# A change to a kernel

A Trainium2 kernel in raw Bass. Each change is traced through the code before it is run; then its result is given, and at the end why.

## The inputs

From the reference program:

~~~python
kernel_name = 'mk_flamingo_gated_d1_seqx_r4_3f2243'
~~~

The reference program's inputs, by name, type and shape:

~~~text
x: float32 [8, 112, 512]
ctx_2048: float32 [8, 375, 512]
g_xattn: float32 [1]
g_ffn: float32 [1]
L0_xattn_ln_w: float32 [512]
L0_xattn_ln_b: float32 [512]
L0_xattn_wq: float32 [2048, 512]
L0_xattn_wq_scale: float32 []
L0_xattn_q_in_scale: float32 [512]
L0_xattn_wqx: float32 [2048, 512]
L0_xattn_wqx_scale: float32 []
L0_xattn_qx_in_scale: float32 [512]
L0_xattn_wk: float32 [1024, 512]
L0_xattn_wk_scale: float32 []
L0_xattn_k_in_scale: float32 [512]
L0_xattn_wv: float32 [1024, 512]
L0_xattn_wv_scale: float32 []
L0_xattn_v_in_scale: float32 [512]
L0_xattn_w_kv_x: float32 [2048, 512]
L0_xattn_qln_w: float32 [128]
L0_xattn_qln_b: float32 [128]
L0_xattn_kln_w: float32 [128]
L0_xattn_kln_b: float32 [128]
L0_xattn_qxln_w: float32 [128]
L0_xattn_qxln_b: float32 [128]
L0_xattn_kxln_w: float32 [128]
L0_xattn_kxln_b: float32 [128]
L0_xattn_wproj: float32 [512, 4096]
L0_xattn_proj_w_scale: float32 []
L0_xattn_proj_in_scale: float32 []
L0_xattn_proj_smooth: float32 [4096]
L0_ffn_Wr: float32 [512, 8]
L0_ffn_Wg: float32 [8, 512, 512]
L0_ffn_Wu: float32 [8, 512, 512]
L0_ffn_Wd: float32 [8, 512, 512]
~~~

## The kernel

This version passes the check below. Parts that the changes do not touch are left out, as marked.

~~~python
from contextlib import ExitStack
import concourse.bass as bass
from concourse import mybir
F32 = mybir.dt.float32
F32R = mybir.dt.float32r
BF16 = mybir.dt.bfloat16
U16 = mybir.dt.uint16
U32 = mybir.dt.uint32
ALU = mybir.AluOpType
ACT = mybir.ActivationFunctionType
AX = mybir.AxisListType.X
P = 128
B, T, D = 8, 112, 512
TC, NC = 375, 3
CT = TC // NC
KB = D // P
NH, G, HD = 16, 8, 128
HPG = NH // G
GP = 4
HP = NH // GP
NT = B * T
EX, FF = 8, 512
FB = FF // P
HALF = NT // 2
TJ = NT // P
# ... lines 26 to 29 left out
FP8_MAX = 448.0
TINY, UP = (127 - 6) << 7, (4 << 7) + (1 << 6)
CQ, CQX, CK, CKX, CVX, CV = 0, 512, 1024, 1280, 1536, 1792
WC = 2048
USED = ((CQ, CQX), (CQX, CK), (CK, CKX), (CV, WC), (CKX, CV))
# ... lines 35 to 39 left out
def transformer_block(nc, x, ctxT, vecs, scalars, smooth, w_in, wproj, Wr, Wg, Wu, Wd, out):
    catd = nc.dram_tensor("cat_scratch", (GP * B, P, 8 * T), BF16)
    cat_w = catd.ap() if hasattr(catd, "ap") else catd
    normed = nc.dram_tensor("normed_rows", (NT, D), F32).ap()
    with ExitStack() as top:
        def sb(ctx, name, shape, dt=F32):
            return ctx.enter_context(nc.sbuf_tensor(name, shape, dt))
        def ps(ctx, name, shape, dt=F32):
            return ctx.enter_context(nc.psum_tensor(name, shape, dt))
        def sem(ctx, name):
            return ctx.enter_context(nc.semaphore(name))
        vec = sb(top, "vec", [P, NV])
        scal = sb(top, "scal", [P, 8])
        gate = sb(top, "gate", [P, 2])
        proj_scale = sb(top, "proj_scale", [P, 1])
        ident = sb(top, "ident", [P, P])
        mhalf = sb(top, "mhalf", [P, 16])
        epst = sb(top, "epst", [P, 16])
        shared = sb(top, "shared", [P, KB * WC])
# ... lines 59 to 64 stand in the diff
            wsc = sb(c, "wsc", [P, 4, KB])
# ... lines 66 to 75 stand in the diff
        self.raw = shared[:, :].rearrange("p (k n) -> p k n", k=KB)
        self.mean = sb(c, "w_mean", [P, KB, LNC // HD])
        self.in_done = [sem(c, f"w_in_done{k}") for k in range(KB)]
        self.seen = sem(c, "w_seen")
        self.sum = sem(c, "w_sum")
        self.mu = sem(c, "w_mu")
        self.cen = sem(c, "w_cen")
    def fetch(self, sp, g, k):
        sp.dma_start(self.raw[:, k, :], self.w_in[g, :, k, :]).then_inc(self.in_done[k], 16)
    def means(self, v, g, k):
        mean = self.mean[:, bass.ds(k, 1), :].rearrange("p a b -> p (a b)")
        v.wait_ge(self.in_done[k], 16 * (g + 2))
        v.wait_ge(self.cen, 4 * g + k + 1)
        v.sem_inc(self.seen, 1)
# ... lines 90 to 94 left out
    def centre(self, act, g, k, part):
        if part == 0:
# ... lines 97 to 99 left out
        for h in range(4 * part, 4 * part + 4):
            cols = self.raw[:, block_k, h * HD:(h + 1) * HD].rearrange("p a b -> p (a b)")
            mean = self.mean[:, block_k, h:h + 1].rearrange("p a b -> p (a b)")
            if h < CKX // HD:
                n = 0 if h < CQX // HD else 1 if h < CK // HD else 2
# ... lines 105 to 107 left out
        if part == 2:
            cols = self.raw[:, block_k, CV:WC].rearrange("p a b -> p (a b)")
            act.activation(cols, cols, ACT.Copy, scale=self.wsc[:, 3, block_k]).then_inc(self.cen, 1)
class SplitWeights:
# ... lines 112 to 122 left out
    def slot(self, half, e, n):
        at = (e + 1) % 2 * KB
        return flat(half[n][:, at:at + KB, :])
    def low(self, v, e, n):
        v.wait_ge(self.h_done[n], e + 1)
        v.tensor_tensor(self.slot(self.lo, e, n), flat(self.raw[n][:, :, :]),
                        self.slot(self.hi, e, n).bitcast(F32), ALU.subtract).then_inc(self.l_done[n], 1)
class Results:
    def __init__(self, c, sb, sem, catd):
        self.catd = catd
        self.held = sb(c, "results", [P, 4 * 8 * T], BF16)
# ... lines 134 to 147 left out
    def rounded(self, v, t):
# ... lines 149 to 153 left out
        v.tensor_tensor(self.cat[:, :], y[:, :], self.e[:, :], ALU.subtract).then_inc(self.ct_done, 1)
# ... lines 155 to 157 left out
def normed_rows(shared):
    return shared[:, KB * WC - TJ * D:].rearrange("p (j d) -> p j d", j=TJ)
def normed_channels(shared):
    return shared[:, 0:KB * NT].rearrange("p (k n) -> p k n", k=KB)
def flat(ap):
    return ap.rearrange("p a b -> p (a b)")
def cat_tile(shared):
    return shared[:, 4 * D:4 * D + B * 4 * T].bitcast(BF16).rearrange("p (b n) -> p b n", b=B)
def lin(pos):
    return B * pos[0] + pos[1]
def before(pos):
    g, u = pos
    return (g, u - 1) if u > 0 else (g - 1, B - 1)
def tile_before(pos):
    g, u = pos
    return (g, u - 1) if u > 0 else (g - 1, TJ - 1)
def has_tile(pos):
    return pos[1] < TJ
def turn_of(pos, j):
    return (j + 3) % 6 if pos == FIRST else j
def pj_no(pos, j):
    return PJ0 + 46 * pos[0] + 6 * pos[1] + turn_of(pos, j) + 1 - (0 if has_tile(pos) else 2)
def st_no(pos, j):
    return ST0 + 45 * pos[0] + 6 * pos[1] + turn_of(pos, j) + 1 - (0 if has_tile(pos) else 3)
def rd_no(pos, j):
    return 3 * TJ * pos[0] + 3 * pos[1] + j + 1
def tr_no(pos, n):
    return TR0 + 77 * pos[0] + 10 * pos[1] + n + 1 - (0 if has_tile(pos) else 3)
# ... lines 186 to 194 stand in the diff
    smg = sb(c, "smg", [P, 8])
    c_raw = sb(c, "c_raw", [P, NC, KB, CT])
    c_hi = sb(c, "c_hi", [P, NC, KB, CT], F32R)
    c_lo = sb(c, "c_lo", [P, NC, KB, CT], F32R)
    xqs = sb(c, "xqs", [P, 4, KB, P], F32R)
    nq = sb(c, "nq", [P, 512])
    nqx = sb(c, "nqx", [P, 512])
    nk = sb(c, "nk", [P, 256])
    nkx = sb(c, "nkx", [P, NC, 256])
    val = sb(c, "val", [P, 2, 256])
    sq = sb(c, "sq", [P, 2, 512])
    sqx = sb(c, "sqx", [P, 2 * HD], BF16)
    re = sb(c, "re", [P, 4, 2, P], BF16)
# ... lines 208 to 214 left out
    smr = sb(c, "smr", [P, GP, 8])
# ... lines 216 to 218 left out
    valx = work[:, at:at + 2 * NC * 256].rearrange("p (a k n) -> p a k n", a=2, k=NC)
    at += 2 * NC * 256
    pcrossT = work[:, at:at + NC * HP * T].rearrange("p (k h t) -> p k h t", k=NC, h=HP)
    xs = work[:, 0:TJ * D].rearrange("p (j d) -> p j d", j=TJ)
    ss = sb(c, "ss", [P, 16])
    va = sb(c, "va", [P, 16])
    rs = sb(c, "rs", [P, 16])
    qT = sb(c, "qT", [P, 2, HP, T])
    qxT = sb(c, "qxT", [P, 2, HP, T])
    kT = sb(c, "kT", [P, 2, 2, T])
    kxT = sb(c, "kxT", [P, 2, TC])
    nmax = sb(c, "nmax", [P, 8])
    lsum = sb(c, "lsum", [P, 8])
# ... lines 232 to 238 stand in the diff
    p_cross = bank[:, 5:7, :]
    p_out = bank[:, 7, :]
    pt = bank[:, :, :].rearrange("p (k a) n -> p k (a n)", k=KB)
    vec_in = sem(c, "vec_in")
    x_in = [sem(c, f"x_in{j}") for j in range(TJ)]
    const_done = sem(c, "const_done")
    pool_self = sem(c, "pool_self")
    bn_done = sem(c, "bn_done0")
    ag_done = sem(c, "ag_done0")
    stat_done = sem(c, "stat_done")
    rstd_pow = sem(c, "rstd_pow0")
    rstd_done = sem(c, "rstd_done")
    normed = sem(c, "normed")
# ... lines 252 to 265 left out
    pj_rdy = sem(c, "pj_rdy")
    pj_done = sem(c, "pj_done")
    rd_done = sem(c, "rd_done")
    va_done = sem(c, "va_done")
    rs_done = sem(c, "rs_done")
    ln_done = sem(c, "ln_done")
    tr_rdy = sem(c, "tr_rdy")
    t_done = sem(c, "t_done")
    pt_done = sem(c, "pt_done")
    ss_rdy = sem(c, "ss_rdy")
    ms_done = sem(c, "ms_done")
    es_done = sem(c, "es_done")
    ns_done = sem(c, "ns_done")
    sx_rdy = sem(c, "sx_rdy")
    mx_done = sem(c, "mx_done")
# ... lines 281 to 286 stand in the diff
    def passes(eng, step):
        step(FIRST, None, 0, "first", None)
        for gp in range(GP - 1):
            for u in range(1, B):
                k = u - 2 if 2 <= u < 2 + KB else None
                step((gp, u), (gp, u - 1), gp + 1, {TJ - 1: "queries", B - 1: "keys"}.get(u), k)
            step((gp + 1, 0), (gp, B - 1), gp + 1, "new", None)
# ... lines 294 to 299 stand in the diff
        return p_self if g == 1 and t[1] >= B - 2 and (t[1] < B - 1 or t[0] == GP - 1) else p_out
    def own_columns(eng, k):
        eng.wait_ge(weights.mu, k + 1)
        for n, (lo, hi) in enumerate(USED[:3]):
            heads = w_raw[:, k, lo:hi].rearrange("p (h d) -> p h d", d=HD)
            mean = weights.mean[:, k, lo // HD:hi // HD].unsqueeze(2).to_broadcast([P, (hi - lo) // HD, HD])
            eng.scalar_tensor_tensor(out=heads, in0=heads, scalar=weights.wsc[:, n, k:k + 1], in1=mean,
                                     op0=ALU.mult, op1=ALU.add)
        cols = w_raw[:, k, CV:WC]
        eng.tensor_scalar(cols, cols, weights.wsc[:, 3, k:k + 1], None, ALU.mult).then_inc(w_cen, 1)
    def split_low(eng, n):
        lo, hi = USED[n]
        return eng.tensor_tensor(w_lo[:, :, lo:hi], w_raw[:, :, lo:hi], w_hi[:, :, lo:hi].bitcast(F32), ALU.subtract)
    @block.sync
    def _(sp):
        def load_w(gp):
# ... lines 316 to 318 left out
            for k in range(KB):
                weights.fetch(sp, gp, k)
# ... lines 321 to 332 left out
        sp.dma_start(w_raw[:, :, CKX:CV], weights.w_in[0, :, :, CKX:CV]).then_inc(wx_in, 16)
        for k in range(NC):
            load_c(0, 0, k)
        for k in range(KB):
            sp.dma_start(w_raw[:, k, 0:CKX], weights.w_in[0, :, k, 0:CKX]).then_inc(weights.in_done[k], 16)
            sp.dma_start(w_raw[:, k, CV:WC], weights.w_in[0, :, k, CV:WC]).then_inc(weights.in_done[k], 16)
        for gp in range(GP):
            s0 = gp * B
            for b in range(2):
                for k in range(NC if s0 + b > 0 else 0):
                    load_c(s0 + b, b, k)
                if gp > 0:
                    results.store(sp, s0 + b - 2)
            if gp + 1 < GP:
                load_w(gp + 1)
            else:
                for n in range(len(USED)):
                    sp.wait_ge(wl_done[n], GP)
                    sp.wait_ge(wh_done[n], GP)
                for n in range(4):
                    sp.dma_start(shared[:, n * D:(n + 1) * D], wproj[0, n]).then_inc(wp_load[n], 16)
                sp.wait_ge(cat_out, 16 * (B + 1))
                sp.dma_start(cat_tile(shared), catd[0:B].rearrange("b p n -> p b n")
                             ).then_inc(cat_load[0], 16)
            with sp.Fori(2, B) as b:
                for k in range(NC):
                    load_c(s0 + b, b, k)
                results.store(sp, s0 + b - 2)
    @block.gpsimd
    def _(pool):
        pool.sem_inc(cl_done, 3)
        pool.memset(ident[:, :], 0.0).then_inc(pool_self, 1)
        pool.memset(mhalf[:, :], -0.5).then_inc(pool_self, 1)
        pool.memset(epst[:, :], EPS).then_inc(pool_self, 1)
        pool.wait_ge(pool_self, 3)
        pool.affine_select(out=ident[:, :], in_=ident[:, :], compare_op=ALU.not_equal, fill=1.0,
                           base=0, pattern=[[-1, P]], channel_multiplier=1).then_inc(const_done, 1)
        for j in range(TJ):
            one = slice(j, j + 1)
            pool.wait_ge(stat_done, j + 1)
            pool.tensor_tensor(root[:, one], mv[:, j, 1:2], mhalf[:, 0:1], ALU.pow).then_inc(rstd_pow, 1)
# ... lines 374 to 377 left out
        def rstd(s, j):
# ... lines 379 to 381 left out
            else:
                pool.wait_ge(pj_done, pj_no(s, j))
            pool.tensor_tensor(va[0:rows, lo:hi], ss[0:rows, lo:hi], epst[0:rows, lo:hi],
# ... lines 385 to 388 left out
            elif s is not FIRST:
                pool.wait_ge(ln_done, st_no(tile_before(s), j))
            pool.tensor_tensor(rs[0:rows, lo:hi], va[0:rows, lo:hi], mhalf[0:rows, lo:hi],
                               ALU.pow).then_inc(rs_done, 1)
        def c_low(s, k):
            pool.wait_ge(ch_done, 3 * (lin(s) + 1) + k + 1)
            pool.wait_ge(pj_rdy, pj_no(before(s), 3 + k))
            pool.tensor_tensor(flat(c_lo[:, k, :, :]), flat(c_raw[:, k, :, :]),
                               flat(c_hi[:, k, :, :]).bitcast(F32), ALU.subtract).then_inc(cl_done, 1)
        def step(s, t, g, change, k):
            if s is None:
# ... lines 400 to 405 left out
            elif has_tile(s):
# ... lines 407 to 411 left out
                if s[1] == TJ - 1:
                    c_low((s[0], B - 1), 0)
# ... lines 414 to 422 left out
    def _(act):
        act.sem_inc(weights.cen, 4)
        act.sem_inc(ch_done, 3)
        act.sem_inc(pj_done, PJ0)
# ... lines 427 to 429 left out
        def w_high(g, n, change):
            if change != "first":
                u, j = ((TJ - 1, 0), (TJ - 1, 1), (TJ - 1, 2), (B - 1, 2), (B - 1, 5))[n]
                act.wait_ge(pj_rdy, pj_no((g - 1, u), j))
# ... lines 434 to 438 left out
            act.activation(w_hi[:, :, lo:hi], w_raw[:, :, lo:hi], ACT.Copy).then_inc(wh_done[n], 1)
        def c_high(s, k):
            act.wait_ge(c_in_done[k], 16 * (lin(s) + 1))
            act.wait_ge(pj_rdy, pj_no(before(s), 3 + k))
            act.activation(flat(c_hi[:, k, :, :]), flat(c_raw[:, k, :, :]), ACT.Copy).then_inc(ch_done, 1)
        def squares(s, j, n):
# ... lines 445 to 450 left out
            act.activation(sq[:, j % 2, 0:n], p_proj[:, j % 2, 0:n], ACT.Square,
                           scale=float(HD) ** -0.5).then_inc(pj_done, 1)
        def summed_squares(s, j):
            act.wait_ge(va_done, st_no(before(s), j))
            act.wait_ge(pj_done, pj_no(s, j) - 1)
            rows, lo, hi = STAT[j]
            kept = sqx if j >= 3 else sq[:, j % 2, :]
            for h in range(hi - lo):
                part = slice(h * HD, (h + 1) * HD)
                last = act.activation(kept[0:rows, part], p_proj[0:rows, j % 2, part], ACT.Square,
                                      scale=float(HD) ** -0.5, accum_out=ss[0:rows, lo + h:lo + h + 1])
            last.then_inc(pj_done, 1)
        def take(s, j):
            bank, par = p_proj[:, j % 2, :], s[1] % 2
            act.wait_ge(pj_rdy, pj_no(s, j))
            if j >= 3:
                act.wait_ge(tr_rdy, tr_no(before(s), 4))
            elif has_tile(s) and s is not FIRST:
                act.wait_ge(tr_rdy, tr_no(tile_before(s), j))
            if j < 2:
                act.activation((nq, nqx)[j][:, :], bank, ACT.Copy)
                squares(s, j, 512)
            elif j == 2:
                act.wait_ge(ou_rdy, 2 * lin(s))
                own = act.activation(val[0:T, par, :], bank[0:T, 256:512], ACT.Copy)
                if has_tile(s):
                    act.activation(nk[:, :], bank[:, 0:256], ACT.Copy)
                    squares(s, j, 256)
                else:
                    own.then_inc(pj_done, 1)
            else:
                act.activation(nkx[0:CT, j - 3, :], bank[0:CT, 0:256], ACT.Copy)
                act.activation(valx[0:CT, par, j - 3, :], bank[0:CT, 256:512], ACT.Copy)
# ... lines 484 to 517 left out
        def scaled_inputs(k):
            for n in range(4):
                last = act.activation(xq[:, n, k, :], pt[:, k, 0:NT], ACT.Identity, bias=xof[:, n, k:k + 1],
                                      scale=xsc[:, n, k:k + 1])
            last.then_inc(y_done, 1)
        def last_step(s, t, g, change):
            turned(t, 0)
            turned(t, 1)
            take(s, 2)
            turned(t, 2)
            c_high(s, 1)
            if change == "keys": w_high(g, 2, change)
            turned(t, 3)
            exp_self(t)
            exp_cross(t, 0)
            exp_cross(t, 1)
            c_high(s, 2)
            turned(t, 4)
            take(s, 3)
            if change == "keys": w_high(g, 3, change)
            take(s, 4)
# ... lines 539 to 544 stand in the diff
            if A and not has_tile(s):
                return last_step(s, t, g, change)
            if change == "new": w_high(g, 4, change)
            if Qt: turned(t, 0)
            if A: take(s, 0)
            if Qt: turned(t, 1)
            if Qt: turned(t, 2)
            if A: c_high(s, 0)
            if Q: turned(t, 3)
            if not A and Q: turned(t, 4)
            if A: take(s, 1)
            if A: c_high(s, 1)
            if Q: exp_self(t)
            if Q: exp_cross(t, 0)
# ... lines 559 to 565 left out
            if k is not None: weights.centre(act, g, k, 0)
            if change == "queries": w_high(g, 0, change)
            if A: take(s, 4)
            if k is not None: weights.centre(act, g, k, 1)
            if k is not None: weights.centre(act, g, k, 2)
            if change == "queries": w_high(g, 1, change)
            if A and s[1] == TJ - 1: c_high((s[0], B - 1), 0)
# ... lines 573 to 592 left out
        act.activation(gate[:, :], scal[:, S_GX:S_GF + 1], ACT.Tanh).then_inc(scal_done, 1)
        for j in range(TJ):
            act.wait_ge(rstd_done, j + 1)
            act.activation(xs[:, j, :], xs[:, j, :], ACT.Identity, bias=shift[:, j:j + 1],
                           scale=root[:, j:j + 1]).then_inc(normed, 1)
# ... lines 598 to 600 left out
    def _(pe):
        pe.sem_inc(pj_rdy, PJ0)
# ... lines 603 to 606 left out
        def of_tokens(out, n, rows, lo, w, g, *blocks):
            if g is not None:
                for block in blocks: pe.wait_ge(wh_done[block], g + 1)
            for i in range(2 * KB):
                k = i % KB
                if g is not None and i == KB:
                    for block in blocks: pe.wait_ge(wl_done[block], g + 1)
                m = pe.matmul(out, xqs[:, n, k, 0:rows], (w_hi, w_lo)[i // KB][:, k, lo:lo + w],
                              start=(i == 0), stop=(i == 2 * KB - 1))
            return m
        def project(s, j, g=None):
            pe.wait_ge(pj_done, pj_no(s, j) - (1 if j == 0 and s == (0, 1) else 2))
            bank = p_proj[:, j % 2, :]
# ... lines 620 to 623 left out
            if j < 2:
                m = of_tokens(bank, j, P, (CQ, CQX)[j], 512, g, j)
            elif j == 2:
                if has_tile(s):
                    of_tokens(bank[:, 0:256], 2, P, CK, 256, g, 2)
                m = of_tokens(bank[0:T, 256:512], 3, T, CV, 256, g, 3)
            else:
                ch = j - 3
                if g is not None and ch == 0: pe.wait_ge(wh_done[4], g + 1)
                pe.wait_ge(ch_done, 3 * (lin(s) + 1) + ch + 1)
                for i in range(3 * KB):
                    k = i % KB
                    a, w = ((c_hi, w_hi), (c_lo, w_hi), (c_hi, w_lo))[i // KB]
                    if i == KB: pe.wait_ge(cl_done, 3 * (lin(s) + 1) + ch + 1)
                    if i == 2 * KB and g is not None and ch == 0: pe.wait_ge(wl_done[4], g + 1)
                    m = pe.matmul(bank[0:CT, :], a[:, ch, k, :], w[:, k, CKX:CV],
                                  start=(i == 0), stop=(i == 3 * KB - 1))
            m.then_inc(pj_rdy, 1)
# ... lines 642 to 652 left out
        def turn(t, n):
            pe.wait_ge(ln_done, st_no(t, (0, 1, 2, 5, 5)[n]))
            bank_free(t, n)
            if n < 3:
                src = (nq, nqx, nk)[n]
                for h in range((4, 4, 2)[n]):
                    m = pe.transpose(turn_bank(n)[:, h * P:(h + 1) * P], src[:, h * P:(h + 1) * P], ident[:, :])
            else:
                for k in range(NC):
                    m = pe.transpose(turn_bank(n)[:, k * CT:(k + 1) * CT],
                                     nkx[0:CT, k, (n - 3) * P:(n - 2) * P], ident[0:CT, 0:CT])
# ... lines 664 to 678 left out
        def turn_self(t):
            pe.wait_ge(ns_done, lin(t) + 2)
            for h in range(HP):
                m = pe.transpose(p_self[0:T, h * T:(h + 1) * T], pself[0:T, h, :], ident[0:T, 0:T])
            m.then_inc(tr_rdy, 1)
        def turn_cross(t, h):
            pe.wait_ge(nx_done, 4 * (lin(t) + 1) + h + 1)
            bank_free(t, 6 + h)
            for k in range(NC):
                m = pe.transpose(p_tr[0:CT, 1 - h % 2, k * T:(k + 1) * T], pcross[0:T, h, k * CT:(k + 1) * CT],
                                 ident[0:T, 0:T])
            m.then_inc(tr_rdy, 1)
        def outputs(t, g):
            par = t[1] % 2
            pe.wait_ge(pt_done, 5 * (lin(t) + 1) + (3, 5)[g])
            pe.wait_ge(pj_done, pj_no(t, 2 if t == FIRST else 5))
            out = out_bank(t, g)
            if out is p_out:
                pe.wait_ge(ya_done, 2 * (lin(t) + 1) + g)
            else:
                pe.wait_ge(pt_done, 5 * (lin(t) + 1) + 1)
            pe.matmul(out[:, 0:HPG * T], val[0:T, par, g * P:(g + 1) * P],
                      flat(pselfT[0:T, HPG * g:HPG * (g + 1), :]), start=True, stop=True)
            for k in range(NC):
                m = pe.matmul(out[:, HPG * T:2 * HPG * T], valx[0:CT, par, k, g * P:(g + 1) * P],
# ... lines 704 to 709 stand in the diff
            project(s, 2)
            turn(t, 2)
            project(s, 3)
            turn(t, 3)
            score_self(t)
            score_cross(t, 0)
            score_cross(t, 1)
            turn(t, 4)
            project(s, 4)
            turn_self(t)
            turn_cross(t, 0)
            score_cross(t, 2)
            turn_cross(t, 1)
# ... lines 723 to 728 left out
        def step(s, t, g, change, k):
            A, Q = s is not None, t is not None
# ... lines 731 to 737 left out
            if change != "new":
                g = None
            if A: project(s, 0, g)
            if Qt: turn(t, 0)
            if Qt: turn(t, 1)
            if A: project(s, 1, g)
            if Qt: turn(t, 2)
            if Q: turn(t, 3)
            if not A: turn(t, 4)
            if not A: score_self(t)
            if A: project(s, 2, g)
            if A and Q: score_self(t)
            if Q: score_cross(t, 0)
# ... lines 751 to 756 stand in the diff
            if Q: turn_cross(t, 1)
# ... lines 758 to 767 stand in the diff
            for k in range(KB):
                m = pe.transpose(pt[:, k, j * P:(j + 1) * P], xs[:, j, k * P:(k + 1) * P], ident[:, :])
            m.then_inc(tr_done, 1)
        passes(pe, step)
    @block.vector
    def _(v):
        v.sem_inc(ln_done, ST0)
        v.sem_inc(pt_done, 5)
        v.sem_inc(ms_done, 1)
        v.sem_inc(ns_done, 1)
        v.sem_inc(mx_done, 4)
        v.sem_inc(nx_done, 4)
        v.sem_inc(ya_done, 2)
        CH = 3
        def smooth_of(g):
            v.wait_ge(ya_done, 2 * B * g + 2)
            v.tensor_copy(smg[:, :], smi[:, bass.ds(g, 1), :].rearrange("p a b -> p (a b)"))
# ... lines 785 to 787 left out
        def w_low_half(g, n, half):
            v.wait_ge(wh_done[n], g + 1)
            (lo, hi), ks = USED[n], slice(2 * half, 2 * half + 2)
            last = v.tensor_tensor(w_lo[:, ks, lo:hi], w_raw[:, ks, lo:hi], w_hi[:, ks, lo:hi].bitcast(F32),
                                   ALU.subtract)
            if half == 1:
# ... lines 794 to 816 left out
        def other_columns():
            heads = w_raw[:, :, CKX:CKX + 2 * HD].rearrange("p k (h d) -> p k h d", d=HD)
            mean = weights.mean[:, :, CKX // HD:CKX // HD + 2]
# ... lines 820 to 823 left out
        def scales_of_weights():
            wsc, wmul = weights.wsc, weights.wmul
# ... lines 826 to 829 left out
            for n, (lo, hi) in enumerate(((0, 4), (4, 8), (8, 10))):
# ... lines 831 to 833 left out
        def constants():
            link(v.reciprocal(smi[:, :, :], smr[:, :, :]))
# ... lines 836 to 838 left out
            link(v.tensor_tensor(proj_scale[:, :], scal[:, S_PIN:S_PIN + 1], scal[:, S_PW:S_PW + 1], ALU.mult))
            v.wait_ge(scal_done, 1)
            link(v.tensor_tensor(proj_scale[:, :], proj_scale[:, :], gate[:, 0:1], ALU.mult))
        def own_means(k):
            mean = weights.mean[:, k, 0:CKX // HD]
            v.wait_ge(weights.in_done[k], 32)
            v.tensor_reduce(mean, w_raw[:, k, 0:CKX].rearrange("p (h d) -> p h d", d=HD),
                            AX, ALU.add).then_inc(weights.sum, 1)
            v.wait_ge(weights.sum, k + 1)
            v.tensor_tensor(mean, mean, weights.wmul[:, k, 0:CKX // HD], ALU.mult).then_inc(weights.mu, 1)
        def rounding(u, half, first, last):
            y = xq[:, :, 2 * half:2 * half + 2, u * P:(u + 1) * P]
            e = re[:, :, :, :]
            v.wait_ge(y_done, 2 * half + 2)
            for n in range(first, last + 1):
                v.wait_ge(rq, 8 * u + 4 * half + n)
# ... lines 855 to 858 left out
                else:
                    ins = v.tensor_tensor(y, y, e, (ALU.add, ALU.subtract)[n - 2])
                ins.then_inc(rq, 1)
        def inputs(s):
# ... lines 863 to 865 left out
            v.wait_ge(pj_rdy, pj_no(before(s), 2))
            if has_tile(s):
                for n in range(3):
                    v.tensor_scalar(xqs[:, n, :, :], xq[:, n, :, u * P:(u + 1) * P], FP8_MAX, -FP8_MAX,
                                    ALU.min, ALU.max)
            v.tensor_scalar(xqs[:, 3, :, 0:T], xq[:, 3, :, u * T:(u + 1) * T], FP8_MAX, -FP8_MAX,
                            ALU.min, ALU.max).then_inc(xqs_done, 1)
        def sums(s, j):
            rows, lo, hi = STAT[j]
            v.wait_ge(pj_done, pj_no(s, j))
            if s is not FIRST:
# ... lines 877 to 911 left out
        def take_self(t):
            v.wait_ge(tr_rdy, tr_no(t, 5))
            v.wait_ge(ou_rdy, 2 * lin(t) + 2)
            v.tensor_copy(flat(pselfT[0:T, :, :]), p_self[0:T, 0:HP * T]).then_inc(pt_done, 1)
        def take_cross(t, h):
            v.wait_ge(tr_rdy, tr_no(t, 6 + h))
            v.wait_ge(ou_rdy, 2 * lin(t) + 2)
            v.tensor_copy(pcrossT[0:CT, :, h, :],
                          p_tr[0:CT, 1 - h % 2, 0:NC * T].rearrange("p (k t) -> p k t", k=NC)).then_inc(pt_done, 1)
        def smoothed(t, g):
            v.wait_ge(ou_rdy, 2 * (lin(t) + 1) + g + 1)
            if lin(t) > 1:
                v.wait_ge(results.ct_done, lin(t) - 1)
            v.tensor_tensor(results.y[lin(t) % 2][:, g * 4 * T:(g + 1) * 4 * T].rearrange("p (a t) -> p a t", t=T),
# ... lines 926 to 931 stand in the diff
            max_cross(t, 0)
            max_cross(t, 1)
            if change == "keys": results.rounded(v, lin(before(t)))
            norm_self(t)
            norm_cross(t, 0)
            norm_cross(t, 1)
            take_self(t)
            take_cross(t, 0)
            max_cross(t, 2)
            take_cross(t, 1)
            max_cross(t, 3)
            scale(s, 3)
            norm_cross(t, 2)
            norm_cross(t, 3)
# ... lines 946 to 951 stand in the diff
                w_low_half(g, 1, 1)
                smoothed(t, 1)
                scale(s, 5)
                w_low(g, 2)
# ... lines 956 to 962 stand in the diff
                return last_step(s, t, g, change)
            spread = s is not None and s[0] == 0 and 1 <= s[1] < TJ - 2
            if A: sums(s, 0)
            if change == "new": w_low(g, 4)
            if change == "new": results.exponents(v, lin(before(t)))
            if Q: max_self(t)
            if Q: max_cross(t, 0)
            if Q: max_cross(t, 1)
            if spread: rounding(s[1] + 2, 0, 0, 1)
            if Q: norm_self(t)
            if Q: norm_cross(t, 0)
            if Q: norm_cross(t, 1)
            if spread: rounding(s[1] + 2, 0, 2, 2)
            if Q: take_self(t)
            if A: sums(s, 1)
            if Q: take_cross(t, 0)
            if Q: max_cross(t, 2)
# ... lines 980 to 985 stand in the diff
            if A: scale(s, 1)
            if change == "new": results.rounded(v, lin(before(t)))
            if spread: rounding(s[1] + 2, 0, 3, 3)
            if A and Q: smoothed(t, 0)
            if Q: take_cross(t, 2)
            if Q: take_cross(t, 3)
            if A: scale(s, 2)
            if Q and not A: smoothed(t, 0)
            if A: inputs((s[0], s[1] + 1))
            if A: scale(s, 3)
            if spread: rounding(s[1] + 2, 1, 0, 1)
            if Q: smoothed(t, 1)
            if A: scale(s, 4)
            if change is None and g is not None and s[1] <= KB: weights.means(v, g, s[1] - 1)
# ... lines 1000 to 1002 left out
            if Q and A: results.exponents(v, lin(t))
            if Q and A and change != "queries": results.rounded(v, lin(t))
# ... lines 1005 to 1019 left out
                smooth_of(g)
                v.sem_inc(rd_done, 3)
                for j in (3, 4, 5, 0, 1, 2):
                    scale(s, j)
                rounding(2, 0, 0, 3)
                rounding(2, 1, 0, 3)
        for j in range(TJ):
            statistics(j)
        scales_of_inputs()
        scales_of_weights()
        other_columns()
        own_means(0)
        own_means(1)
        own_means(2)
# ... lines 1034 to 1040 stand in the diff
    CH = 2 * TJ
    LP = 4
    wr = sb(c, "wr", [P, KB, EX])
    x1 = sb(c, "x1", [P, TJ, D])
    ffn = SplitWeights(c, sb, sem)
    hi, lo, l_done = ffn.hi, ffn.lo, ffn.l_done
    w_raw = shared[:, 0:4 * D].rearrange("p (r d) -> p r d", r=4)
    odd = sb(c, "p_cat", [P, B * NB * T], BF16)
    cat = (cat_tile(shared), odd[:, :].rearrange("p (b n) -> p b n", b=B))
    xs = normed_rows(shared)
    xT = normed_channels(shared)
    st = sb(c, "st1", [P, TJ, 6])
# ... lines 1053 to 1060 stand in the diff
        if i < TI - 1:
            return ((p_h, slice(0, FF)),)
        return ((p_h, slice(0, FF // 2)), (p_x, slice(FF // 2, FF)))
    def catr(m):
        return flat((hi, lo)[m // 2 % 2][2][:, 0:KB, :])[:, m % 2 * NT:(m % 2 + 1) * NT]
    top = sb(c, "top", [P, TJ, EX])
    pr = sb(c, "pr", [P, TJ, EX])
    m1 = sb(c, "m1", [P, TJ])
    idx = sb(c, "idx", [P, TJ, EX], U32)
    idf = sb(c, "idf", [P, TJ, 2])
    one_hot = sb(c, "one_hot", [P, 2, TJ, EX])
    chosen = sb(c, "chosen", [P, TJ, EX], BF16)
    full = sb(c, "full", [P, EX, TJ])
    n_tiles = sb(c, "n_tiles", [P, EX])
# ... lines 1075 to 1104 left out
    def in_odd(at, n, dt):
        return odd[:, at:at + n] if dt is BF16 else odd[:, at:at + 2 * n].bitcast(dt)
    y = in_odd(0, 2 * D, F32).rearrange("p (r d) -> p r d", r=2)
    lane_hot = in_odd(4 * D, CH * P, BF16).rearrange("p (n l) -> p n l", n=CH)
    at = 4 * D + CH * P
# ... lines 1110 to 1116 left out
    xr = shared[:, 0:3 * D].rearrange("p (r d) -> p r d", r=3)
    xh = sb(c, "xh", [P, 2, D], F32R)
    xl = sb(c, "xl", [P, 2, D], F32R)
    sg, up_out, hf = (results.held[:, 2 * k * FF:2 * (k + 1) * FF].bitcast(F32) for k in range(3))
    hh = sb(c, "hh", [P, D], F32R)
    hl = sb(c, "hl", [P, D], F32R)
    p_count, p_rank, pg, pu, pd, p_x, p_h = (acc[:, j, :] for j in range(TJ))
    p_where = p_row[:, 0:2 * TI]
    p_share = p_row[:, 64:64 + 3 * TI]
# ... lines 1126 to 1181 left out
    def _(sp):
        def load_cat(i, r):
            sp.dma_start(cat[r], catd[(2 * i + r) * B:(2 * i + r + 1) * B].rearrange("b p n -> p b n")
                         ).then_inc(cat_load[r], 16)
        def load_w(m):
            sp.wait_ge(hi_done, m - 3)
            sp.wait_ge(lo_done, m - 3)
            sp.dma_start(w_raw[:, m % 4, :], wproj[m // NB, m % NB]).then_inc(w_load[m % 4], 16)
        load_cat(0, 1)
        for m in range(4, M):
            if m in (N, N + NB):
                r = (m - N) // NB
                sp.wait_ge(cr_done, NB * (r + 1))
                if r == 1:
                    sp.wait_ge(results.stored, 16 * (GP * B + 1))
                load_cat(1, r)
            load_w(m)
            if m in (5, 7):
                results.store(sp, GP * B - 2 + (m - 5) // 2)
# ... lines 1201 to 1208 left out
        normed_b = normed.rearrange("(j p) d -> p j d", p=P)
# ... lines 1210 to 1219 left out
    def _(pool):
# ... lines 1221 to 1243 left out
        pool.tensor_scalar(minus[:, :], ident[:, :], -1.0, None, ALU.mult).then_inc(const_done, 1)
# ... lines 1245 to 1247 left out
        pool.memset(tri[:, :], 1.0 / D).then_inc(const_done, 1)
        for j in range(TJ):
            one = slice(j, j + 1)
            pool.wait_ge(stat_done, j + 1)
            pool.tensor_tensor(rstd[:, one], mv[:, j, 1:2], mhalf[:, 0:1], ALU.pow).then_inc(rstd_pow, 1)
            pool.wait_ge(rstd_pow, j + 1)
            pool.tensor_tensor(shift[:, one], mv[:, j, 0:1], rstd[:, one], ALU.mult).then_inc(rstd_done, 1)
        def gather(i):
            if i >= 3:
                pool.wait_ge(tx_rdy, i - 2)
            pool.indirect_dma_start(
                out=xr[:, i % 3, :], out_offset=None, in_=normed[:, :],
# ... lines 1260 to 1275 left out
        pool.wait_ge(cr_done, M)
# ... lines 1277 to 1294 left out
    def _(act):
        def weights_high(m):
            act.wait_ge(w_load[m % 4], 16 * (m // 4 + 1))
            if m >= 8:
                act.wait_ge(mm_done, m - 7)
            act.activation(w_half(hi, m), w_raw[:, m % 4, :], ACT.Copy).then_inc(hi_done, 1)
        def first_expert_high(n):
            act.wait_ge(ffn.load[n], 16)
            act.activation(ffn.slot(hi, 0, n), flat(ffn.raw[n][:, :, :]), ACT.Copy).then_inc(ffn.h_done[n], 1)
        for m in range(M):
# ... lines 1305 to 1311 left out
        def channels(j):
            act.wait_ge(tr_done, j + 1)
            act.activation(xT[:, :, j * P:(j + 1) * P], acc[:, j, :].rearrange("p (k t) -> p k t", k=KB),
                           ACT.Copy).then_inc(xT_done, 1)
        act.wait_ge(lo_done, M)
# ... lines 1317 to 1323 left out
        def rows_high(i):
# ... lines 1325 to 1327 left out
            act.activation(xh[:, i % 2, :], p_x[:, :], ACT.Copy).then_inc(xh_done, 1)
        def rows_low(i):
            act.wait_ge(sx_rdy, i + 1)
            act.activation(xl[:, i % 2, :], p_x[:, :], ACT.Copy).then_inc(xl_done, 1)
# ... lines 1332 to 1336 left out
        def upward(i):
# ... lines 1338 to 1340 left out
            act.activation(up_out[:, :], pu[:, :], ACT.Copy).then_inc(up_done, 1)
        def inner_high(i):
# ... lines 1343 to 1345 left out
            for bank, cols in inner_banks(i):
                act.activation(hh[:, cols], bank[:, cols], ACT.Copy).then_inc(hh_done, 1)
        def inner_low(i):
            for n, (bank, cols) in enumerate(inner_banks(i)):
# ... lines 1350 to 1352 left out
                act.activation(hl[:, cols], bank[:, cols], ACT.Copy).then_inc(hl_done, 1)
        def result(i):
# ... lines 1355 to 1359 left out
            act.activation(y[:, i % 2, :], (pd if i < TI - 1 else pg)[:, :], ACT.Copy, scale=gate_of[:, 0, i:i + 1]).then_inc(y_done, 1)
# ... lines 1361 to 1368 left out
                rows_high(i + 1)
                rows_low(i + 1)
            if 1 <= i < TI - 1:
                result(i - 1)
            inner_high(i)
        inner_low(TI - 1)
        result(TI - 2)
        result(TI - 1)
    @block.tensor
    def _(pe):
        def ready(m):
            pe.wait_ge(hi_done, m + 1)
            pe.wait_ge(lo_done, m + 1)
            pe.wait_ge(cr_done, m + 1)
# ... lines 1383 to 1389 stand in the diff
            pe.wait_ge(const_done, 5)
            pe.wait_ge(wr_in, 16)
            for k in range(KB):
                mm = pe.matmul(p_row[:, 0:EX], tri[:, :], wr[:, k, :], start=(k == 0), stop=(k == KB - 1))
# ... lines 1394 to 1400 stand in the diff
                router_means()
        def last_blocks(j):
            for m in range(M - LB, M):
                if j == 0:
                    ready(m)
                mm = block_of(m, j)
            mm.then_inc(acc_done, 1)
        def turn_sums(j):
            pe.wait_ge(x1_done, j + 1)
            for k in range(KB):
                t = pe.transpose(acc[:, j, k * P:(k + 1) * P], x1[:, j, k * P:(k + 1) * P], ident[:, :])
            t.then_inc(tr_done, 1)
        def logits(j):
            pe.wait_ge(xT_done, j + 1)
            for k in range(KB):
                mm = pe.matmul(acc[:, j, 0:EX], xT[:, k, j * P:(j + 1) * P], wr[:, k, :],
# ... lines 1417 to 1435 left out
        pe.matmul(ranks[:, 0:last, :], tri_bf[:, :], chosen[:, 0:last, :], start=True, stop=False,
                  skip_group_check=True)
        for j in range(last - 1):
            pe.matmul(ranks[:, j + 1:last, :], ones_bf[:, :],
                      chosen[:, j, :].unsqueeze(1).to_broadcast([P, last - 1 - j, EX]),
                      start=False, stop=(j == last - 2), skip_group_check=True)
        for j in range(last):
            pe.matmul(ranks[:, last, :], ones_bf[:, :], chosen[:, j, :], start=(j == 0), stop=False,
                      skip_group_check=True)
        pe.wait_ge(chosen_done, TJ)
        pe.matmul(p_count[:, 0:EX], ones_bf[:, :], chosen[:, last, :], start=False, stop=True)
        pe.matmul(ranks[:, last, :], tri_bf[:, :], chosen[:, last, :], start=False, stop=True,
                  skip_group_check=True).then_inc(rank_rdy, 1)
# ... lines 1449 to 1458 left out
        def turn_rows(i):
# ... lines 1460 to 1462 left out
            for k in range(KB):
                mm = pe.matmul(p_x[:, k * P:(k + 1) * P], xr[:, i % 3, k * P:(k + 1) * P], ident[:, :],
                               start=(k == 0), stop=False, is_transpose=True, skip_group_check=True)
            mm.then_inc(tx_rdy, 1)
        def rest_of_rows(i):
            pe.wait_ge(xh_done, i + 1)
            pe.matmul(p_x[:, :], minus[:, :], xh[:, i % 2, :], start=False, stop=True,
                      skip_group_check=True).then_inc(sx_rdy, 1)
        def turn_inner(i):
# ... lines 1472 to 1475 left out
            for k in range(FB):
                bank = banks[k * len(banks) // FB][0]
                mm = pe.matmul(bank[:, k * P:(k + 1) * P], hf[:, k * P:(k + 1) * P], ident[:, :],
                               start=(k * len(banks) % FB == 0), stop=False, is_transpose=True,
                               skip_group_check=True)
            mm.then_inc(th_rdy, 1)
        def rest_of_inner(i):
            for n, (bank, cols) in enumerate(inner_banks(i)):
                pe.wait_ge(hh_done, i + 1 + n)
                pe.matmul(bank[:, cols], minus[:, :], hh[:, cols], start=False, stop=True,
                          skip_group_check=True).then_inc(sh_rdy, 1)
        def products(bank, a_hi, a_lo, n, at, ks):
            for k in ks:
                for m in range(3):
                    a, w = ((a_hi, hi), (a_hi, lo), (a_lo, hi))[m]
                    mm = pe.matmul(bank[:, :], a[:, k * P:(k + 1) * P],
# ... lines 1492 to 1537 left out
    def _(v):
# ... lines 1539 to 1543 left out
        def weights_low(m):
            r = m // NB % 2
            v.wait_ge(cat_load[r], 16 * (m // N + 1))
            if m >= 4:
                v.wait_ge(mm_done, m - 3)
            v.tensor_scalar(catr(m).rearrange("p (b t) -> p b t", b=B),
                          cat[r][:, :, m % NB * T:(m % NB + 1) * T], FP8_MAX, -FP8_MAX,
                            ALU.min, ALU.max).then_inc(cr_done, 1)
            v.wait_ge(hi_done, m + 1)
            v.tensor_tensor(w_half(lo, m), w_raw[:, m % 4, :], w_half(hi, m).bitcast(F32),
                            ALU.subtract).then_inc(lo_done, 1)
        for m in range(M):
            if m in (2, 4):
                results.exponents(v, GP * B - 2 + (m - 2) // 2)
                results.rounded(v, GP * B - 2 + (m - 2) // 2)
# ... lines 1559 to 1561 left out
        def residual(j):
            v.wait_ge(acc_done, j + 1)
            v.scalar_tensor_tensor(out=x1[:, j, :], in0=acc[:, j, :], scalar=proj_scale[:, 0:1],
# ... lines 1565 to 1573 left out
        def route(j):
            v.wait_ge(lg_rdy, j + 1)
            lp = acc[:, j, 0:EX]
            link(v.max(top[:, j, :], lp))
            link(v.max_index(idx[:, j, :], top[:, j, :], lp))
# ... lines 1579 to 1583 left out
        def centre_logits():
            link(v.tensor_tensor(pr[:, :, :], top[:, :, :], top[:, :, 0:1].to_broadcast([P, TJ, EX]),
                                 ALU.subtract))
# ... lines 1587 to 1589 left out
        def centre_router():
            v.wait_ge(wr_mean, 1)
            v.tensor_tensor(wr[:, :, :], wr[:, :, :], p_row[:, 0:EX].unsqueeze(1).to_broadcast([P, KB, EX]),
                            ALU.subtract).then_inc(wr_cen, 1)
# ... lines 1594 to 1639 left out
        def gates():
# ... lines 1641 to 1647 left out
            link(v.tensor_scalar(m1[:, :], m1[:, :], gate[:, 1:2], None, ALU.mult))
# ... lines 1649 to 1651 left out
            for k in range(3):
                link(v.tensor_copy(g_part[:, k, :], g_rest[:, k, :]))
                if k < 2:
                    link(v.tensor_tensor(g_rest[:, k + 1, :], g_rest[:, k, :], g_part[:, k, :], ALU.subtract))
# ... lines 1656 to 1664 left out
        def split(e, n, done):
            v.wait_ge(ffn.load[n], 16 * (e + 1))
            if done is not None:
# ... lines 1668 to 1682 left out
        v.wait_ge(cr_done, M)
# ... lines 1684 to 1697 left out
def kernel(**inputs):
# ... lines 1699 to 1715 left out
    w_in = np.concatenate([w.reshape(GP, n, KB, P).transpose(0, 3, 2, 1) for w, n in parts], axis=3)
    order = (1, 2, 0, 3)
    wproj = a[L + "wproj"].T.reshape(2, GP, 2, HPG, P, D).transpose(*order, 4, 5).reshape(GP, 8, P, D)
    smooth = a[L + "proj_smooth"].reshape(2, GP, 2, HPG, P).transpose(*order, 4).reshape(GP, 8, P)
    ctxT = a["ctx_2048"].reshape(B, NC, CT, KB, P).transpose(0, 1, 4, 3, 2)
# ... lines 1721 to 1731 left out
    o = nc.dram_tensor("out_0", (B, T, D), F32, kind="ExternalOutput").ap()
    transformer_block(nc, *args, o)
    r = run_bass_kernel_spmd(nc, [feed], core_ids=[0])
    return r.results[0]["out_0"]
~~~

## The check

Each version is built for the chip and then run in the instruction-level simulator with its race detector on. The run must end, and the outputs must be finite and agree with the reference within bounds. A version can fail by a data race, a semaphore race, a deadlock, NaN or inf, wrong values, a read of memory that it has not written, or a refusal by the build. The simulator fills memory that was never written with NaN and refuses most reads of bytes that still belong to an earlier tile.

## Change 1, to the kernel above

~~~diff
--- before.py
+++ after.py
@@ -59,6 +59,7 @@
         wp_load = [sem(top, f"wp_load{r}") for r in range(4)]
         cat_load = [sem(top, f"cat_load{r}") for r in range(2)]
         results = Results(top, sb, sem, cat_w)
+        bank = ps(top, "bank", [P, 8, 512])
         with ExitStack() as c:
             xq = sb(c, "xq", [P, 4, KB, NT], BF16)
             smi = sb(c, "smi", [P, GP, 8])
@@ -66,10 +67,11 @@
             wmul = sb(c, "wmul", [P, KB, LNC // HD])
             weights = CentredWeights(c, sb, sem, w_in, shared, wsc, wmul)
             attention(nc, c, sb, ps, sem, x, vecs, scalars, smooth, ctxT, wproj, cat_w, vec, scal, gate,
-                      proj_scale, ident, mhalf, epst, xq, smi, weights, shared, wp_load, cat_load, results)
+                      proj_scale, ident, mhalf, epst, xq, smi, weights, shared, wp_load, cat_load, results,
+                      bank)
         with ExitStack() as c:
             projected_experts(nc, c, sb, ps, sem, x, wproj, cat_w, (Wg, Wu, Wd), Wr, ident, mhalf, proj_scale,
-                              gate, shared, wp_load, cat_load, results, normed, out)
+                              gate, shared, wp_load, cat_load, results, bank, normed, out)
 class CentredWeights:
     def __init__(self, c, sb, sem, w_in, shared, wsc, wmul):
         self.w_in, self.wsc, self.wmul = w_in, wsc, wmul
@@ -186,9 +188,10 @@
 def td_no(pos, n):
     return TD0 + 37 * pos[0] + 5 * pos[1] + n + 1 - (0 if has_tile(pos) else 3)
 PJ0, ST0, TR0, TD0 = 6, 6, 10, 5
+M0, J0 = 4, 2
 FIRST = (0, 0)
 def attention(nc, c, sb, ps, sem, x, vecs, scalars, smooth, ctxT, wproj, catd, vec, scal, gate,
-              proj_scale, ident, mhalf, epst, xq, smi, weights, shared, wp_load, cat_load, results):
+              proj_scale, ident, mhalf, epst, xq, smi, weights, shared, wp_load, cat_load, results, bank):
     w_raw, w_cen = weights.raw, weights.cen
     w_hi = sb(c, "w_hi", [P, KB, WC], F32R)
     w_lo = sb(c, "w_lo", [P, KB, WC], F32R)
@@ -232,7 +235,6 @@
     linv = sb(c, "linv", [P, 8])
     pself = sb(c, "pself", [P, HP, T])
     pselfT = sb(c, "pselfT", [P, HP, T])
-    bank = ps(c, "bank", [P, 8, 512])
     p_proj = bank[:, 0:2, :]
     p_tr = bank[:, 2:4, :]
     p_self = bank[:, 4, :]
@@ -281,6 +283,9 @@
     ex_done = sem(c, "ex_done")
     nx_done = sem(c, "nx_done")
     ou_rdy = sem(c, "ou_rdy")
+    first_high = sem(c, "first_high")
+    first_cat = sem(c, "first_cat")
+    first_low = sem(c, "first_low")
     ya_done, cat_out = results.ya_done, results.stored
     dv = sem(c, "dve_chain1")
     block = c.enter_context(nc.Block())
@@ -294,6 +299,8 @@
         for u in range(1, B):
             step((GP - 1, u), (GP - 1, u - 1), None, None, None)
         step(None, (GP - 1, B - 1), None, None, None)
+    def first_cat_of(n):
+        return w_hi[:, n, CQX:CQX + 3 * T]
     def turn_bank(n):
         return p_cross[:, 1, :] if n == 3 else p_tr[:, {0: 0, 1: 1, 2: 0, 4: 1}[n], :]
     def out_bank(t, g):
@@ -539,6 +546,11 @@
             exp_cross(t, 2)
             exp_cross(t, 3)
             take(s, 5)
+            if g is None:
+                for n in range(M0):
+                    act.wait_ge(wp_load[n], 16)
+                    act.wait_ge(pj_rdy, pj_no((GP - 1, TJ - 1), 1))
+                    act.activation(w_hi[:, n, CQ:CQX], shared[:, n * D:(n + 1) * D], ACT.Copy).then_inc(first_high, 1)
         def step(s, t, g, change, k):
             A, Q = s is not None and change != "first", t is not None
             Qt = Q and has_tile(t)
@@ -704,6 +716,14 @@
                               flat(pcrossT[0:CT, k, HPG * g:HPG * (g + 1), :]),
                               start=(k == 0), stop=(k == NC - 1))
             m.then_inc(ou_rdy, 1)
+        def first_blocks(n):
+            pe.wait_ge(pj_done, pj_no((GP - 1, B - 1), 5))
+            pe.wait_ge(first_cat, n + 1)
+            pe.wait_ge(first_low, n + 1)
+            for j in range(J0):
+                for part, half in enumerate((w_hi, w_lo)):
+                    pe.matmul(bank[:, j, :], first_cat_of(n)[:, j * P:(j + 1) * P], half[:, n, CQ:CQX],
+                              start=(n == 0 and part == 0), stop=False, skip_group_check=True)
         def last_step(s, t):
             turn(t, 0)
             turn(t, 1)
@@ -751,6 +771,8 @@
             if Q: score_cross(t, 1)
             if A and Q: turn(t, 4)
             if A: project(s, 3, g)
+            if not A: first_blocks(0)
+            if not A: first_blocks(1)
             if Q: turn_self(t)
             if Q: turn_cross(t, 0)
             if Q: score_cross(t, 2)
@@ -758,10 +780,12 @@
             if Q: score_cross(t, 3)
             if A: project(s, 4)
             if Q: outputs(t, 0)
+            if not A: first_blocks(2)
             if Q: turn_cross(t, 2)
             if Q: turn_cross(t, 3)
             if A: project(s, 5)
             if Q: outputs(t, 1)
+            if not A: first_blocks(3)
         pe.wait_ge(const_done, 1)
         for j in range(TJ):
             pe.wait_ge(normed, j + 1)
@@ -926,6 +950,16 @@
                             out_bank(t, g)[:, 0:4 * T].rearrange("p (a t) -> p a t", t=T),
                             smg[:, 4 * g:4 * g + 4].unsqueeze(2).to_broadcast([P, 4, T]),
                             ALU.mult).then_inc(ya_done, 1)
+        def first_results(n):
+            v.wait_ge(pj_rdy, pj_no((GP - 1, TJ - 1), 1))
+            v.wait_ge(cat_load[0], 16)
+            v.tensor_scalar(first_cat_of(n).rearrange("p (b t) -> p b t", t=T),
+                            cat_tile(shared)[:, 0:3, n * T:(n + 1) * T], FP8_MAX, -FP8_MAX,
+                            ALU.min, ALU.max).then_inc(first_cat, 1)
+        def first_weights_low(n):
+            v.wait_ge(first_high, n + 1)
+            v.tensor_tensor(w_lo[:, n, CQ:CQX], shared[:, n * D:(n + 1) * D], w_hi[:, n, CQ:CQX].bitcast(F32),
+                            ALU.subtract).then_inc(first_low, 1)
         def last_step(s, t, g, change):
             if change == "keys": w_low_half(g, 1, 0)
             max_self(t)
@@ -946,6 +980,9 @@
             take_cross(t, 2)
             take_cross(t, 3)
             if change == "keys": inputs((s[0] + 1, 0))
+            if g is None:
+                for n in range(M0):
+                    first_results(n)
             smoothed(t, 0)
             scale(s, 4)
             if change == "keys":
@@ -956,7 +993,9 @@
                 w_low(g, 3)
             else:
                 scale(s, 5)
+                first_weights_low(0)
                 smoothed(t, 1)
+                first_weights_low(1)
         def step(s, t, g, change, k):
             A, Q = s is not None and change != "first", t is not None
             if A and not has_tile(s):
@@ -980,6 +1019,8 @@
             if A: scale(s, 0)
             if Q: take_cross(t, 1)
             if Q: max_cross(t, 3)
+            if not A: first_weights_low(2)
+            if not A: first_weights_low(3)
             if A: sums(s, 2)
             if Q: norm_cross(t, 2)
             if Q: norm_cross(t, 3)
@@ -1034,7 +1075,7 @@
         passes(v, step)
 STAT = ((P, 0, 4), (P, 4, 8), (P, 8, 10), (CT, 10, 12), (CT, 12, 14), (CT, 14, 16))
 def projected_experts(nc, c, sb, ps, sem, x, wproj, catd, W, Wr, ident, mhalf, proj_scale, gate,
-                      shared, w_load, cat_load, results, normed, out):
+                      shared, w_load, cat_load, results, bank, normed, out):
     NB, LB = 8, 4
     N = 2 * NB
     M = N * GP // 2
@@ -1053,8 +1094,8 @@
     mv = sb(c, "mv1", [P, TJ, 2])
     rstd = sb(c, "rstd1", [P, TJ])
     shift = sb(c, "shift", [P, TJ])
-    acc = ps(c, "p_acc", [P, TJ, D])
-    p_row = ps(c, "p_row", [P, 512])
+    acc = bank[:, 0:TJ, :]
+    p_row = bank[:, TJ, :]
     def w_half(half, m):
         return half[m // KB % 2][:, m % KB, :]
     def inner_banks(i):
@@ -1383,7 +1424,7 @@
         def block_of(m, j):
             for part, half in enumerate((hi, lo)):
                 mm = pe.matmul(acc[:, j, :], catr(m)[:, j * P:(j + 1) * P], w_half(half, m),
-                               start=(m == 0 and part == 0), stop=(m == M - 1 and part == 1),
+                               start=(m == 0 and part == 0 and j >= J0), stop=(m == M - 1 and part == 1),
                                skip_group_check=True)
             return mm
         def router_means():
@@ -1394,7 +1435,7 @@
             mm.then_inc(wr_mean, 1)
         for m in range(M - LB):
             ready(m)
-            for j in range(TJ):
+            for j in range(J0 if m < M0 else 0, TJ):
                 mm = block_of(m, j)
             mm.then_inc(mm_done, 1)
             if m == N:
~~~

### Trace

1. Hunks in order.
 - Top level: `bank` [P, 8, 512] fp32 is allocated in `top` and passed to both phases.
 - Position helpers: `M0, J0 = 4, 2`, and `attention` takes `bank`. Its own `bank` allocation goes.
 - New semaphores: `first_high`, `first_cat`, `first_low`.
 - `first_cat_of(n)` is `w_hi[:, n, 512:848]`.
 - ACT `last_step`, for `g is None`: four copies of `shared[:, n*D:(n+1)*D]` into `w_hi[:, n, 0:512]`.
 - PE: `first_blocks(n)` into banks 0 and 1, called under `if not A` in `step` at four places.
 - Vector: `first_results`, `first_weights_low`. The calls are n = 0..3 of the former and n = 0, 1 of the latter in `last_step`, and n = 2, 3 of the latter in `step` under `if not A`.
 - Second phase: `acc` = banks 0..6, `p_row` = bank 7. The `start` flag is dropped for j < 2, and m < 4 skips j = 0, 1.

2. PSUM space. `bank` takes 8 x 512 x 4 = 16384 bytes per partition, all of PSUM. TJ = 896/128 = 7, so the former second phase took 7 + 1 banks, also all of it. Now one tensor serves both phases and nothing else is allocated in PSUM in the printed lines. This fits.

3. The ACT copies. `act.wait_ge(wp_load[n], 16)` covers the DMA `shared[:, n*D:(n+1)*D] <- wproj[0, n]`, and 16 is the full count that the Trainium skill's DMA page requires. The old content of `w_hi[:, n, 0:512]` is last read by `project((3, 6), 0)`. The wait is pj_no((3, 6), 1) = 6 + 138 + 36 + 1 + 1 = 182. That increment rides on the last matmul of project 1, and matmuls complete in program order, so the reads of blocks 0 and 1 have ended. The same wait in `first_results` guards columns 512:848. The region closes.

4. The cat operand. `cat_tile(shared)` holds columns 2048..5631 and is loaded after `cat_out` reaches 144. The wait `cat_load[0]` >= 16 precedes the read. The next increment of that semaphore is `load_cat(1, 0)` in the second phase, after `cr_done` has reached 8. The columns b = 0..2 give 336 tokens, and j = 0, 1 needs 256. Shapes agree: 3 x 112 on both sides. This closes.

5. The product. `first_blocks` starts bank j with n = 0, part = 0 and accumulates seven further matmuls. The second phase continues with `start` False for j < 2 and begins at m = 4. The Trainium skill's PSUM page says a matmul without `first_mm` adds where the bit is set, and those bits are set over all 512 columns by then. `pe.wait_ge(pj_done, pj_no((GP - 1, B - 1), 5))` frees banks 0 and 1 from the last take. The arithmetic is consistent.

6. Who calls the new functions? Question: does `not A` hold only in the final step `step(None, (3, 7), None, None, None)`? `passes` begins with `step(FIRST, None, 0, "first", None)`.
 - PE: `A, Q = s is not None, t is not None`. For FIRST, A is True, so `first_blocks` is not called. For the final step A is False. Good there.
 - Vector: `A, Q = s is not None and change != "first", t is not None`. For FIRST, s is (0, 0) and change is "first", so A is False.

7. The first vector trip by hand. `if A and not has_tile(s)` is not taken. `spread` needs 1 <= s[1], so it is False at 0. Every `if A`, `if Q`, `if spread` and `change == "new"` line is skipped. Then comes `if not A: first_weights_low(2)`. The lines between `def step` and this call are all printed, and none returns for "first". The tail of the step, `smooth_of(g)`, `v.sem_inc(rd_done, 3)` and `for j in (3, 4, 5, 0, 1, 2): scale(s, j)`, shows that the vector engine's work for FIRST comes later in this same function.
 So the vector queue executes `v.wait_ge(first_high, 3)` in its very first step.

8. Can `first_high` reach 3 by then? It is a new semaphore, so unchanged left-out lines cannot increment it. The only increment is in ACT's `last_step` under `if g is None`. `last_step` is entered at s = (0,7), (1,7), (2,7) with g = 1, 2, 3, and at s = (3,7) with g None. Only the last of these increments.

9. Can ACT reach (3, 7) without the vector engine? ACT at `step((0, 1), (0, 0), ...)` runs `turned(t, 0)` and `take(s, 0)`. `take` waits for `pj_rdy` at pj_no((0, 1), 0) = 6 + 0 + 6 + 0 + 1 = 13. The FIRST step leaves 6 + 6 = 12 at most, so `project((0, 1), 0)` must run, and it reads `xqs`, prepared by the vector engine in `inputs`. The printed `turn(t, 0)` on PE waits for `ln_done` at st_no(FIRST, 0) = 6 + 0 + 0 + 3 + 1 = 10. `ln_done` starts at ST0 = 6, and the normalising `scale(FIRST, j)` calls that should raise it stand behind the blocked wait.
 `turn(t, 0)` comes before `project(s, 1)`, `project(s, 2)` and all later PE work, and `take(s, 1)` on ACT waits for that. The body of `scale` is left out, but even without it every step needs vector results: `turn_self` waits for `ns_done` >= lin(t) + 2, which starts at 1, and `norm_self` is traced only after FIRST's step on the vector queue. The vector queue is in order, so nothing after the wait runs. The cycle is closed: vector waits for ACT at (3, 7), ACT waits for PE, PE waits for vector.

10. The final-step call order, had the first trip been harmless. Vector runs `first_weights_low(0)` and `(1)` in (3, 7)'s `last_step`, then 2 and 3 in the final step. ACT issues all four copies at the end of its `last_step`. Vector's `first_weights_low(0)` waits for ACT, which must first pass `take(s, 5)`. That take needs `project((3, 7), 5)`, and where PE places it in its own `last_step` is left out. This point is not decided and is not needed.

11. Weighing. The storage hand-over, bank reuse and load waits hold on the printed lines. The fault is the guard `if not A` on the vector engine, which is also true for the "first" step. The wait for `first_high` >= 3 is met before any new write happens, on every schedule, with no possible increment ahead of it. No new data access precedes it that could race. The forecast is a deadlock in the first vector step.

Verdict before the run: it deadlocks (chance of passing: 2 in 100).

### Result

The version deadlocked.

~~~text
DeadlockException: Deadlock detected!
simulate(): machine quiescent with 26 timeline(s) still parked — deadlock:
  core 0 I-10065: parked on SemWait { wait: SyncWait { sync_type: semaphore, id: 176, ant_name: Some("first_high"), wait_mode: sem_ge_imm, wait_value: Some(3), wait_reg: None }, receive_overhead_ns: 7 }
  core 0 I-1683: parked on SemWait { wait: SyncWait { sync_type: semaphore, id: 158, ant_name: Some("pj_rdy"), wait_mode: sem_ge_imm, wait_value: Some(7), wait_reg: None }, receive_overhead_ns: 4 }
  core 0 I-454: parked on SemWait { wait: SyncWait { sync_type: semaphore, id: 159, ant_name: Some("pj_done"), wait_mode: sem_ge_imm, wait_value: Some(7), wait_reg: None }, receive_overhead_ns: 35 }
[cut]
~~~

## Trying a fix

Steps 6 to 9 found it: the vector engine's `not A` also holds for change "first". The parked wait `first_high` >= 3 is `first_weights_low(2)` there, n + 1 = 3. The parked `pj_rdy` and `pj_done` waits for 7 follow. The guard must name the final step alone.

~~~diff
--- before.py
+++ after.py
@@ -1020,6 +1020,6 @@
             if Q: take_cross(t, 1)
             if Q: max_cross(t, 3)
-            if not A: first_weights_low(2)
-            if not A: first_weights_low(3)
+            if s is None: first_weights_low(2)
+            if s is None: first_weights_low(3)
             if A: sums(s, 2)
             if Q: norm_cross(t, 2)
~~~

Only the final step has `s` None, so both calls run once, after `first_weights_low(0)` and `(1)`, and `first_low` reaches 4 in order. PE's own `A` needs no change. The remaining risk is a fault the first wait hid: the last matmuls of `first_blocks(3)` carry no increment, so the hand-over of `w_hi` rests on the end of the block. A left-out order in PE's `last_step` is a smaller risk. Chance of passing: 82 in 100.

The patched version passed the check.

The run confirms that the guard alone held the program up, and that the hand-over of `w_hi` and banks 0 and 1 passes in the simulator; the patched version was not run on a chip. The patch cures the fault: both calls stay in the final step and nothing of the change is given up.

## Why change 1 failed

The rule comes from the code: a wait may stand only on a trip on which the increments that it counts have come or can still come. Before the change, the printed lines of the vector engine's `step` that used these flags asked for `A` or `Q`, or for both, so "first" skipped them; `not A` without `Q` was the new test. A chip would hang too: the hang guide in the Trainium skill names unsatisfiable semaphore waits as a usual cause.

The trace in hindsight. Steps 6 to 8 decided it, and they hold: the differing definitions of `A`, the first vector trip, and the single place that raises `first_high`. Step 9 closes the cycle at (0, 1), with waits of 13 and 10. That chain is sound as a bound, but the message shows the stall earlier, at 7, inside FIRST. Step 10's doubt, the placing of `project((3, 7), 5)` in left-out PE lines, is settled for the simulator by the patched version, which keeps those calls. Steps 3 to 5 raised no second fault, and that version keeps the same storage, copies and accumulation.

To carry over. When a call is guarded by a local flag in a schedule shared by several engines, evaluate the flag as each engine defines it for the first and the last trip, and check that any wait inside the call can be met on every trip that reaches it.
